# A change to a kernel

A Trainium2 kernel in raw Bass. Each change is traced through the code before it is run; then its result is given, and at the end why.

## The inputs

From the reference program:

~~~python
kernel_name = 'mk_flamingo_gated_d1_seqx_r8_f49a71'
~~~

The reference program's inputs, by name, type and shape:

~~~text
x: float32 [32, 64, 128]
ctx_1024: float32 [32, 64, 128]
g_xattn: float32 [1]
g_ffn: float32 [1]
L0_xattn_wq: float32 [128, 128]
L0_xattn_bq: float32 [128]
L0_xattn_wk: float32 [128, 128]
L0_xattn_bk: float32 [128]
L0_xattn_wv: float32 [128, 128]
L0_xattn_bv: float32 [128]
L0_xattn_wo: float32 [128, 128]
L0_xattn_bo: float32 [128]
L0_ffn_Wr: float32 [128, 8]
L0_ffn_br: float32 [8]
L0_ffn_Wg: float32 [8, 128, 512]
L0_ffn_Wu: float32 [8, 128, 512]
L0_ffn_Wd: float32 [8, 512, 128]
~~~

## The kernel

This version passes the check below. Parts that the changes do not touch are left out, as marked.

~~~python
from contextlib import ExitStack, contextmanager
import concourse.bass as bass
from concourse import mybir
ALU = mybir.AluOpType
ACT = mybir.ActivationFunctionType
AX = mybir.AxisListType
F32 = mybir.dt.float32
F16 = mybir.dt.float16
BF16 = mybir.dt.bfloat16
I32 = mybir.dt.int32
P = 128
NEG = -1.0e30
EPS = 1.0e-5
class LoopChain:
    def __init__(self, eng, chain, steps, turns):
        self.eng, self.chain, self.steps, self.turns = eng, chain, steps, turns
        self.snap = eng.snap
    @contextmanager
    def Fori(self, start, end):
        with self.eng.Fori(start, end) as i:
            self.chain.turn(i - start, self.steps)
            yield i
        self.chain.end(self.turns)
class Chain:
    def __init__(self, eng, sem):
        self.eng, self.sem, self.base, self.n, self.steps = eng, sem, 0, 0, 0
    def __call__(self, instruction):
        instruction.then_inc(self.sem, 1)
        self.n += 1
        self.eng.wait_ge(self.sem, self.base + self.n)
    def turn(self, i, steps):
        self.start, self.steps = self.n, steps
        self.base = self.eng.snap(i * steps)
    def end(self, turns):
        assert self.n - self.start == self.steps, (self.n - self.start, self.steps)
        self.base, self.n = 0, self.start + self.steps * turns
def flamingo_gated_block(nc, x, ctx_in, g_xattn, g_ffn, wq, bq, wk, bk, wv, bv, wo, bo, Wr, br, Wg, Wu, Wd, out):
    B, T, D = x.shape
    E, _, H = Wg.shape
    HEADS = 16
    HD = D // HEADS
    SCALE = HD ** -0.5
    N = B * T
    NT = N // P
    NQ = NT // 4
    RS4 = 4
    HC = H // P
    K = 2
    FT = (N * K) // P + E - 1
    TRASH = E * N
    XROWS = TRASH + (FT - N * K // P) * P
    R6 = 6
    XW = 2 * D + 2
    assert (T, D, HD, HC, NQ, E, FT) == (64, P, 8, 4, 4, 8, 39)
    x_t = x.rearrange("(t b) q c -> (b q) t c", b=2)
    c_t = ctx_in.rearrange("(t b) q c -> (b q) t c", b=2)
    out_t = out.rearrange("(t b) q c -> (b q) t c", b=2)
    with ExitStack() as ctx:
        def sb(name, shape, dt):
            return ctx.enter_context(nc.sbuf_tensor(name, shape, dt))
        def sem(name):
            return ctx.enter_context(nc.semaphore(name))
        def dram(name, shape, dt):
            return nc.dram_tensor(name, shape, dt, kind="Internal").ap()
# ... lines 65 to 67 left out
        X = sb("X", [P, NT, D], F32)
        C = sb("C", [P, NT, D], F32)
        XN = sb("XN", [P, 2, 4, D], F32)
        xT = sb("xT", [P, 2, 512], F32)
        cT = sb("cT", [P, 2, 512], F32)
        QKX = sb("QKX", [P, 2 * K * 4 * XW], F16)
        QK = QKX[:, 0:4096].rearrange("p (a n h t) -> p a n h t", a=2, n=2, h=2)
# ... lines 75 to 80 left out
        WO = sb("WO", [P, D], F32)
# ... lines 82 to 99 left out
        before = sb("before", [P, P], BF16)
        ones_b = sb("ones_b", [P, P], BF16)
        QE = sb("QE", [P, RS4, 8, 4, 64], F16)
        KS = sb("KS", [P, RS4, 4, P], F16)
        VB = sb("VB", [P, NT, HEADS, 36], F16)
        VW = HEADS * 36
        VR = sb("VR", [P, 4, VW], F16)
        VBf = VB[:, :, :, :].rearrange("p t h w -> p (t h w)")
        MX = sb("MX", [P, 2, 8, 2], F32)
        P32 = sb("P32", [P, 2, 512], F32)
        PH = sb("PH", [P, 2, 1024], F16)
        PL = sb("PL", [P, 2, 1024], F16)
        SM = sb("SM", [P, 8, 18], F32)
        RS = sb("RS", [P, 8, 2], F32)
        YA = VB[:, :, :, :].rearrange("p t h w -> p (t h w)")[:, 0:NT * K * D * 2].bitcast(F32)\
# ... lines 115 to 120 left out
        nt = sb("nt", [P, NT], F32)
        X2 = C
        O = sb("O", [P, 2, D], F32)
        OT = xT[:, 0, 0:2 * P].rearrange("p (a n) -> p a n", a=2)
# ... lines 125 to 128 left out
        XHL = [XHLa[:, 0], XHLa[:, 1], XHLb[:, 0], XHLb[:, 1]]
# ... lines 130 to 142 left out
        runs = sb("runs", [P, E], F32)
        gw = sb("gw", [P, NT, K], F32)
        cnt_i = sb("cnt_i", [1, E], I32)
        cnt_f = sb("cnt_f", [1, E], F32)
# ... lines 147 to 156 left out
        WS = sb("WS", [P, 2, 3, 512], F32)
        EW = 4 * H + 2 * D * HC
        WE = sb("WE", [P, E * EW], F16)
        XG = sb("XG", [P, R6, XW], F16)
        XGT = sb("XGT", [P, 2, 2, P], F16)
        QEf = QE[:, :, :, :, :].rearrange("p a r g t -> p (a r g t)").bitcast(F32)
        SG = QEf[:, 0:2 * H].rearrange("p (a n) -> p a n", a=2)
        HF = QEf[:, 2 * H:4 * H].rearrange("p (a n) -> p a n", a=2)
        HH = sb("HH", [P, 2, 2, H], F16)
        HT = sb("HT", [P, 2, 2, H], F16)
        YS = sb("YS", [P, R6, D], F32)
        bank = [ctx.enter_context(nc.psum_tensor(f"bank{i}", [P, 512], F32)) for i in range(8)]
        def down_half(e, k):
            w = WE[:, bass.ds(e * EW + 4 * H, 2 * D * HC)]
            return w.rearrange("p (h k n) -> p k h n", h=HC, k=2)[:, k]
        parts_k = parts[:, 0:4].rearrange("t c (d r g) k -> t r (c d) (g k)", r=4, g=4)
        parts_q = parts[:, 3:6].rearrange("t c (d r g) k -> t r (c d) (g k)", r=4, g=4)
        s_weights = sem("s_weights")
        s_x = [sem(f"s_x_in{i}") for i in range(NQ)]
        s_c = [sem(f"s_c_in{i}") for i in range(NQ)]
        s_pool = sem("s_pool")
        s_turns = sem("s_turns")
# ... lines 179 to 187 left out
        s_dve = sem("s_dve")
# ... lines 189 to 244 left out
        s_ysent = [sem(f"s_ysent{i}") for i in range(R6)]
        s_ya = [sem(f"s_ya{i}") for i in range(4)]
        s_pool_sum = sem("s_pool_sum")
        s_weighed = sem("s_weighed")
        s_fin = sem("s_fin")
        s_fin_pool = sem("s_fin_pool")
        s_out = sem("s_out")
        N_CONST = 14
        BATCHES = ((0, 1), (2, 3))
        N_W = 4 + 2 + 6
        block = ctx.enter_context(nc.Block())
        def experts(eng, ffn_step, bases=None):
            load = bases or (lambda first, n, turn: None)
            load(0, 2, 0)
            ffn_step(0, 0, 0, True, False, False)
            ffn_step(1, 1, 0, True, True, False)
            with eng.Fori(0, R6) as turn:
                i = eng.snap(turn * R6)
                load(i, R6 + 2, turn)
                for u in range(2, 2 + R6):
                    ffn_step(i + u, u, i, True, True, True)
            load(FT - 3, 3, R6)
            ffn_step(FT - 1, 2, R6 * R6, "last", True, True)
            ffn_step(FT, 3, R6 * R6, False, True, True)
            ffn_step(FT + 1, 4, R6 * R6, False, False, True)
        def attention(eng, lead, follow):
            def steps(t0, i):
                for u in range(4):
                    if not isinstance(t0, int) or t0 + u + 2 < NT:
                        lead(t0 + u + 2, (u + 2) % 4, i + (u + 2) // 4)
                    follow(t0 + u, u, i)
            lead(0, 0, 0)
            lead(1, 1, 0)
            steps(0, 0)
            with eng.Fori(1, NQ - 1) as i:
                steps(eng.snap(4 * i), i)
            steps(NT - 4, NQ - 1)
        def load_expert(eng, e, par):
            eng.dma_start(WS[:, par, 0, :], Wg[bass.ds(e, 1)].rearrange("o d h -> (o d) h")).then_inc(s_ws[par], 16)
            eng.dma_start(WS[:, par, 1, :], Wu[bass.ds(e, 1)].rearrange("o d h -> (o d) h")).then_inc(s_ws[par], 16)
            eng.dma_start(WS[:, par, 2, :].rearrange("p (c n) -> p c n", c=HC),
                          Wd[bass.ds(e, 1)].rearrange("o (c p) n -> p (o c) n", p=P)).then_inc(s_ws[par], 16)
        OCOL = 288
# ... lines 288 to 290 left out
        RKC = [8 * E, 0]
        def tiles(quarters):
            return slice(4 * quarters[0], 4 * quarters[-1] + 4)
        @block.sync
        def _(sp):
            for n, w in enumerate((wq, wk, wv, wo)):
                sp.dma_start(w_nat[:, n, :], w).then_inc(s_weights, 16)
            for t in range(NQ):
                sp.dma_start(X[:, 4 * t:4 * t + 4, :], x_t[:, 4 * t:4 * t + 4, :]).then_inc(s_x[t], 16)
            for t in range(NQ):
                sp.dma_start(C[:, 4 * t:4 * t + 4, :], c_t[:, 4 * t:4 * t + 4, :]).then_inc(s_c[t], 16)
            def write_parts(t, par):
                sp.wait_ge(s_lo, 3 * t + 2)
                for c, (q_half, k_half) in enumerate(((0, 0), (0, 1), (1, 0))):
                    for n, half in enumerate((q_half, k_half)):
                        sp.dma_start(parts[4 * t:4 * t + 4, 3 * (1 - n) + c].rearrange("t p k -> p t k"),
                                     QK[:, par, n, half, :].rearrange("p (t k) -> p t k", t=4)).then_inc(s_parts[par], 16)
            def load_stack(t, u):
                for r in range(4):
                    rows = slice(32 * r, 32 * r + 24)
                    sp.dma_start(QE[rows, u, :, r, :],
                                 parts_q[bass.ds(t, 1), r].rearrange("t p (a q) -> (t p) a q", q=64)).then_inc(s_stack[u], 16)
                sp.dma_start(KS[:, u, :, :].rearrange("p g k -> p (g k)"),
                             parts_k[bass.ds(t, 1)].rearrange("t r p k -> (t r) p k")).then_inc(s_stack[u], 16)
            sp.wait_ge(s_dconsts, 3)
            write_parts(0, 0)
            sp.wait_ge(s_parts[0], 96)
            for u in range(RS4):
                load_stack(u, u)
                if u + 1 < NQ:
                    write_parts(u + 1, (u + 1) % 2)
            for p_ in (0, 1):
                sp.wait_ge(s_parts[p_], 2 * 96)
            sp.wait_ge(s_consts, N_CONST)
            r_fill = routed.rearrange("(n p m) w -> n p m w", p=P, m=15)
            def fill_rows(n):
                sp.dma_start(r_fill[bass.ds(n, 1)].rearrange("o p m w -> (o p) m w"),
                             fill[:, :].unsqueeze(1).to_broadcast([P, 15, XW])).then_inc(s_fill, 16)
            with sp.Fori(0, NQ - 1) as i:
                for u in range(RS4):
                    sp.wait_ge(s_st[1], 4 * i + u + 1)
                    load_stack(4 * i + u + 4, u)
                    if u < 3:
                        fill_rows(3 * i + u)
            sp.wait_ge(s_fill, 16 * r_fill.shape[0])
            sp.wait_ge(s_sent, 16 * K * NT)
            sp.wait_ge(s_table, 2)
            def load_rows(j, u):
                row = sp.value_load(tile_row[0:1, bass.ds(j, 1)], min_val=0, max_val=XROWS - P)
                sp.dma_start(XG[:, u, :], routed[bass.ds(row, P), :]).then_inc(s_xg[u], 16)
            for j in range(R6):
                load_rows(j, j)
            with sp.Fori(1, 6) as i:
                for u in range(R6):
                    sp.wait_ge(s_ysent[u], i * 16)
                    load_rows(R6 * i + u, u)
            for u in range(FT - 6 * R6):
                sp.wait_ge(s_ysent[u], 6 * 16)
                load_rows(6 * R6 + u, u)
            for u in range(R6):
                sp.wait_ge(s_ysent[u], 16 * (7 if u < FT - 6 * R6 else 6))
            r_out = expert_out[0:N * K, :].rearrange("(t p k) n -> p t (k n)", p=P, k=K)
            for q in (0, 3, 1, 2):
                sp.dma_start(YA[:, 4 * q:4 * q + 4, :], r_out[:, 4 * q:4 * q + 4, :]).then_inc(s_ya[q], 16)
            for q in range(NQ):
                if q < NQ - 1:
                    sp.wait_ge(s_fin, q + 1)
                else:
                    sp.wait_ge(s_fin_pool, 1)
                sp.dma_start(out_t[:, 4 * q:4 * q + 4, :], X2[:, 4 * q:4 * q + 4, :]).then_inc(s_out, 16)
            sp.wait_ge(s_out, 16 * NQ)
        @block.gpsimd
        def _(pool):
            const = Chain(pool, s_consts)
            pool.memset(ident[:, :], 0.0).then_inc(s_pool, 1)
            pool.wait_ge(s_pool, 1)
            def diagonal(t):
                const(pool.affine_select(out=t[:, :], in_=t[:, :], compare_op=ALU.not_equal, fill=1.0,
                                         base=0, pattern=[[-1, P]], channel_multiplier=1))
            diagonal(ident)
            pool.memset(VB[:, :, :, :].rearrange("p t h w -> p (t h w)").bitcast(F32), 0.0)
            pool.memset(ident16[:, :], 0.0)
            pool.memset(identb[:, :], 0.0)
            pool.memset(mask_q[:, :], 0.0)
            pool.memset(shift_w[:, :, :], 0.0)
            pool.memset(shift_m[:, :, :], 0.0)
            pool.memset(before[:, :], 1.0)
            pool.memset(ones_b[:, :], 1.0)
            pool.memset(fill[:, :].bitcast(F32), 0.0).then_inc(s_pool, 1)
            pool.wait_ge(s_pool, 2)
            for t in (ident16, identb):
                diagonal(t)
            for r in (0, 1):
                m = mask_q[64 * r:64 * r + 64, :]
                const(pool.affine_select(out=m, in_=m, compare_op=ALU.is_ge, fill=NEG,
                                   base=0, pattern=[[-1, 64]], channel_multiplier=1))
            m = shift_w[0:64, :, :].rearrange("p v (b k) -> p (v b) k", b=2)
            const(pool.affine_select(out=m, in_=m, compare_op=ALU.is_ge, fill=NEG,
                               base=0, pattern=[[0, 16], [-1, 64]], channel_multiplier=1))
            m = shift_w[64:80, :, :].rearrange("p v (b k) -> p v b k", b=2)
            const(pool.affine_select(out=m, in_=m, compare_op=ALU.not_equal, fill=1.0,
                               base=0, pattern=[[-2, 8], [-1, 2], [0, 64]], channel_multiplier=1))
            m = shift_m[0:64, :, :].rearrange("p a (b k) -> p (a b) k", b=2)
            const(pool.affine_select(out=m, in_=m, compare_op=ALU.not_equal, fill=1.0,
                               base=0, pattern=[[0, 4], [-1, 64]], channel_multiplier=1))
            const(pool.affine_select(out=before[:, :], in_=before[:, :], compare_op=ALU.is_gt, fill=0.0,
                               base=0, pattern=[[1, P]], channel_multiplier=-1))
            const(pool.memset(VB[0:64, :, :, 8:9], 1.0))
            const(pool.memset(VB[64:P, :, :, 17:18], 1.0))
            const(pool.iota(eint[:, :], pattern=[[1, E]], channel_multiplier=0))
            const(pool.iota(jint[:, :], pattern=[[1, FT]], channel_multiplier=0))
            const(pool.memset(fill[:, 2 * D:XW].bitcast(I32), N * K))
            def low_halves(i, par):
                e = 2 * i + par
                pool.wait_ge(s_wh[par], i + 1)
                g_hi, u_lo = WE[:, bass.ds(e * EW, 2 * H)], WE[:, bass.ds(e * EW + 2 * H, 2 * H)]
                pool.tensor_tensor(u_lo, WS[:, par, 0:2, :].rearrange("p k n -> p (k n)"), g_hi, ALU.subtract)
                pool.tensor_tensor(down_half(e, 1),
                                   WS[:, par, 2, :].rearrange("p (h n) -> p h n", h=HC),
                                   down_half(e, 0),
                                   ALU.subtract).then_inc(s_wl[par], 1)
            def lead(t, u, i):
                pass
            def follow(t, u, i):
                if u % 2 and not (isinstance(t, int) and t == NT - 1):
                    low_halves(i, u // 2)
                    if not (isinstance(i, int) and i == NQ - 1):
                        pool.wait_ge(s_wl[u // 2], i + 1)
                        load_expert(pool, 2 * i + u // 2 + 2, u // 2)
# ... lines 420 to 423 left out
            ids = Chain(pool, s_ids)
            for q in range(NQ):
                ids(pool.iota(XHL[q][:, :, :, 2 * D:XW].bitcast(I32).rearrange("p k t o -> p k (t o)"),
                              pattern=[[1, K], [K * P, 4]], base=4 * K * P * q, channel_multiplier=K))
            attention(pool, lead, follow)
            pool.wait_ge(s_fill, 16 * 9)
            for n, quarters in enumerate(BATCHES):
                pool.wait_ge(s_pos, n + 1)
                for q in quarters:
                    pool.wait_ge(s_xhl, q + 1)
                    for k in range(K):
                        for j in range(4):
                            t = 4 * q + j
                            pool.indirect_dma_start(
                                out=routed[:, :], out_offset=bass.IndirectOffsetOnAxis(ap=pos[:, k, t:t + 1], axis=0),
                                in_=XHL[q][:, k, j, :], in_offset=None).then_inc(s_sent, 16)
            low_halves(NQ - 1, 1)
            last_row = pool.to_reg(N * K - 1)
            def scatter(j, u):
                pool.wait_ge(s_table, 2)
                pool.wait_ge(s_yev, j + 1)
                pool.sem_inc(s_turns, 1)
                pool.indirect_dma_start(
                    out=expert_out[:, :],
                    out_offset=bass.IndirectOffsetOnAxis(ap=XG[:, u, 2 * D:XW].bitcast(I32), axis=0),
                    in_=YS[:, u, :], in_offset=None,
                    bounds_check=last_row, oob_is_err=False).then_inc(s_ysent[u], 16)
# ... lines 451 to 455 left out
            sums = Chain(pool, s_pool_sum)
            quarter = slice(4 * (NQ - 1), 4 * NQ)
            for k in range(K):
                pool.wait_ge(s_weighed, k + 1)
                last = pool.tensor_tensor(X2[:, quarter, :], X2[:, quarter, :], YA[:, quarter, D * k:D * k + D], ALU.add)
                if k == 0:
                    sums(last)
            last.then_inc(s_fin_pool, 1)
        @block.scalar
        def _(act):
# ... lines 466 to 485 left out
            def rsqrt(v_ready, n, done, ts):
                act.wait_ge(v_ready, n)
                step(act.activation(lnv[:, ts], ve[:, ts], ACT.Ln))
                act.activation(r0[:, ts], lnv[:, ts], ACT.Exp, scale=-0.5).then_inc(done, 1)
            rsqrt(s_var, 1, s_rs, slice(0, NT))
            act.wait_ge(s_bias, 1)
            for t in range(NQ):
                par = t % 2
                act.wait_ge(s_tr, 2 * t + 1)
# ... lines 495 to 506 left out
                for b in (0, 1):
                    rows = slice(64 * b, 64 * b + 64)
                    v = act.activation(VB[rows, 4 * t:4 * t + 4, :, 9 * b:9 * b + 8],
                                       bank[6 + par][rows, :].rearrange("p (t h d) -> p t h d", t=4, d=HD), ACT.Copy)
                v.then_inc(s_hi, 1)
            def output_out(t, u):
                act.wait_ge(s_ot, t + 1)
                turned = bank[6][0:64, P:3 * P].rearrange("p (b r q) -> p r b q", b=2, r=2)
                for r in (0, 1):
                    last = act.activation(OT[64 * r:64 * r + 64, u % 2, :].rearrange("p (b q) -> p b q", b=2),
                                          turned[:, r], ACT.Copy)
                last.then_inc(s_otev, 1)
            def normed_out(q):
                act.wait_ge(s_x2t, q + 1)
                act.activation(XN2T[:, q % 2, :], xt_bank[q][:, :], ACT.Copy).then_inc(s_x2ev, 1)
            def weights_high(i, par):
                act.wait_ge(s_ws[par], 48 * (i + 1))
                act.activation(WE[:, bass.ds((2 * i + par) * EW, 2 * H)],
                               WS[:, par, 0:2, :].rearrange("p k n -> p (k n)"), ACT.Copy)
                act.activation(down_half(2 * i + par, 0),
                               WS[:, par, 2, :].rearrange("p (h n) -> p h n", h=HC), ACT.Copy).then_inc(s_wh[par], 1)
            def values(t, u):
                act.activation(VR[:, u, :], VBf[:, bass.ds(t * VW, VW)], ACT.Copy)
            def shift(u):
                act.activation(shift_m[64:80, u % 2, :], bank[6][0:16, 0:P], ACT.Copy, scale=-1.0).then_inc(s_shift, 1)
            def lead(t, u, i):
                if isinstance(t, int) and t == 1:
                    act.wait_ge(s_mt, 1)
                    shift(0)
                    act.wait_ge(s_lo, 3 * NQ)
                    values(0, 0)
            def follow(t, u, i):
                end = t if isinstance(t, int) else 2
                later = end > 0
                if end == NT - 2:
                    normed_out(1)
                for gp in (0, 1):
                    act.wait_ge(s_st[gp], t + 1)
                    if later:
                        act.wait_ge(s_pl[gp], t)
                    act.activation(P32[:, gp, :], bank[2 + gp][:, :], ACT.Exp).then_inc(s_exp[gp], 1)
                    act.wait_ge(s_exp[gp], t + 1)
                    act.activation(PH[:, u % 2, 512 * gp:512 * gp + 512], P32[:, gp, :], ACT.Copy).then_inc(s_ph[gp], 1)
                    if gp == 0 and end >= 2:
                        output_out(t - 2, u)
                if not (isinstance(t, int) and t == NT - 1):
                    shift(u + 1)
                    values(t + 1, (u + 1) % 4)
                if u % 2 and end != NT - 1:
                    weights_high(i, u // 2)
                if end == NT - 4:
                    rsqrt(s_rv, 1, s_rrs, tiles(BATCHES[0]))
                if end == NT - 3:
                    normed_out(0)
            attention(act, lead, follow)
            output_out(NT - 2, 0)
            output_out(NT - 1, 1)
            rsqrt(s_rv, 2, s_rrs, tiles(BATCHES[1]))
            weights_high(NQ - 1, 1)
            act.wait_ge(s_gin, 1)
            act.activation(m2[:, tiles(BATCHES[0])], m2[:, tiles(BATCHES[0])], ACT.Exp).then_inc(s_gexp, 1)
            for q in BATCHES[1]:
                normed_out(q)
            act.wait_ge(s_gin, 2)
            act.activation(m2[:, tiles(BATCHES[1])], m2[:, tiles(BATCHES[1])], ACT.Exp).then_inc(s_gexp, 1)
            def silu(s, p):
                act.wait_ge(s_gu, s + 1)
                act.activation(SG[:, p, :], bank[p][:, :], ACT.Silu).then_inc(s_silu, 1)
            def high(s, p):
                act.wait_ge(s_h, s + 1)
                act.activation(HH[:, p, 0, :], HF[:, p, :], ACT.Copy).then_inc(s_hh, 1)
            def hidden_out(p, k):
                return act.activation(HT[:, p, k, :], bank[4 + p][:, :].bitcast(F16)[:, H * k:H * k + H], ACT.Copy)
            def ffn_step(s, u, i, gu, th, dn):
                if gu:
                    silu(s, u % 2)
                if th:
                    act.wait_ge(s_ht, s + 1)
                    hidden_out((u + 1) % 2, 0)
                if gu:
                    high(s, u % 2)
                if th:
                    hidden_out((u + 1) % 2, 1).then_inc(s_htev, 1)
            experts(act, ffn_step)
            for q in (NQ - 1, NQ - 2):
                act.wait_ge(s_ya[q], 16)
                for k in range(K):
                    for t in range(4 * q, 4 * q + 4):
                        part = YA[:, t, D * k:D * k + D]
                        last = act.activation(part, part, ACT.Copy, scale=gw[:, t, k:k + 1])
                    last.then_inc(s_weighed, 1)
        @block.tensor
        def _(pe):
            def mm(o, a, b, start, stop=False):
                return pe.matmul(o, a, b, start=start, stop=stop, skip_group_check=True)
            pe.wait_ge(s_consts, 1)
            pe.wait_ge(s_weights, 16 * N_W)
            for n in range(4):
                tr = pe.transpose(bank[n][:, 0:P], w_nat[:, n, :], ident[:, :])
            tr.then_inc(s_wt, 1)
            pe.wait_ge(s_wperm, 1)
            pe.transpose(bank[4][:, 0:P], woP[:, :], ident[:, :]).then_inc(s_wt, 1)
            pe.wait_ge(s_wperm, 2)
            for n in (0, 1):
                pe.transpose(bank[6][:, n:n + 1], b_row[:, n, :], ident[0:1, 0:1])
            pe.wait_ge(s_wev, 4)
            mm(bank[5][:, 0:P], bvb[:, :], woT[:, :], True, True).then_inc(s_wt, 1)
            pe.wait_ge(s_wev, 5)
            pe.wait_ge(s_bias, 1)
            for t in range(NQ):
                par = t % 2
                pe.wait_ge(s_c[t], 16)
                pe.wait_ge(s_trev, 2 * t)
                for j in range(4):
                    tr = pe.transpose(bank[1][:, P * j:P * j + P], C[:, 4 * t + j, :], ident[:, :])
                tr.then_inc(s_tr, 1)
                pe.wait_ge(s_xn, t + 1)
                for j in range(4):
                    tr = pe.transpose(bank[0][:, P * j:P * j + P], XN[:, par, j, :], ident[:, :])
                tr.then_inc(s_tr, 1)
                if t >= 2:
                    pe.wait_ge(s_lo, 3 * (t - 1))
                pe.wait_ge(s_trev, 2 * t + 1)
                mm(bank[4 + par][:, :], wkT[:, :], cT[:, par, :], True, True).then_inc(s_qkv, 1)
                pe.wait_ge(s_trev, 2 * t + 2)
                mm(bank[2 + par][:, :], wqT[:, :], xT[:, par, :], True, True).then_inc(s_qkv, 1)
                for j in range(4):
                    v = mm(bank[6 + par][:, P * j:P * j + P], cT[:, par, P * j:P * j + P], wvT[:, :], j == 0, True)
                v.then_inc(s_qkv, 1)
            pe.wait_ge(s_consts, N_CONST)
            def turn_output(t, u):
                for b in (0, 1):
                    at = P + P * b
                    tr = pe.transpose(bank[6][0:64, at:at + P], O[:, u % 2, 64 * b:64 * b + 64], ident[:, :])
                tr.then_inc(s_ot, 1)
            def project(t, u):
                pe.wait_ge(s_otev, t + 1)
                mm(bank[4 + u % 2][:, OCOL:OCOL + P], OT[:, u % 2, :], WO[:, :], True, True).then_inc(s_op, 1)
            def turn_normed(q):
                pe.wait_ge(s_xn2, q + 1)
                if q == 1:
                    pe.wait_ge(s_x2ev, q)
                for j in range(4):
                    tr = pe.transpose(xt_bank[q][:, P * j:P * j + P], XN2[:, 4 * q + j, :], ident[:, :])
                tr.then_inc(s_x2t, 1)
            def route(n, q):
                pe.wait_ge(s_x2ev, q + 1 if n else BATCHES[n][-1] + 1)
                for j in range(4):
                    at = E * (4 * (q % 2) + j)
                    lgm = mm(lg_bank[n][:, at:at + E], XN2T[:, q % 2, P * j:P * j + P], wr_sb[:, :], at == 0, True)
                lgm.then_inc(s_lg, 1)
            def count(n):
                pe.wait_ge(s_oh, n + 1)
                ts = tiles(BATCHES[n])
                end = ts.stop + (ts.stop == NT)
                at = lambda t: RKC[n] + E * (t - ts.start)
                mm(rk_bank[n][:, at(ts.start):at(ts.stop)], before[:, :], ohb[:, ts, :].rearrange("p t e -> p (t e)"), n == 1)
                for i in range(end - 1):
                    first = max(i + 1, ts.start)
                    rk = mm(rk_bank[n][:, at(first):at(end)], ones_b[:, :],
                            ohb[:, i, :].unsqueeze(1).to_broadcast([P, end - first, E]), False, True)
                rk.then_inc(s_rk, 1)
            def max_rows(u):
                pe.transpose(bank[6][0:16, 0:P], MX[:, u % 2, :, :].rearrange("p v b -> p (v b)"), ident[:, :])\
                  .then_inc(s_mt, 1)
            def lead(t, u, i):
# ... lines 673 to 676 left out
                for b in (0, 1):
                    toks = slice(64 * b, 64 * b + 64)
                    mm(bank[b][:, :], identb[:, :], mask_q[:, :].unsqueeze(1).to_broadcast([P, 8, 64]), True)
                    for rp in (0, 1):
# ... lines 681 to 686 left out
                if isinstance(t, int) and t == 1:
                    pe.wait_ge(s_lo, 3 * (NQ - 1))
                    max_rows(0)
            def products(t, u):
# ... lines 691 to 702 left out
            def follow(t, u, i):
                pe.wait_ge(s_shift, t + 1)
                end = t if isinstance(t, int) else 2
                if end == NT - 2:
                    pe.wait_ge(s_max, NT)
# ... lines 708 to 711 left out
                if end == 0:
                    pe.wait_ge(s_lo, 3 * NQ)
                for gp in (0, 1):
                    if gp == 1 and end >= 2:
# ... lines 716 to 723 left out
                    for g2 in (0, 1):
                        for b in (0, 1):
                            toks = slice(64 * b, 64 * b + 64)
                            st = mm(bank[2 + gp][64 * b:64 * b + 64, 256 * g2:256 * g2 + 256],
                                    KS[:, u, 2 * gp + g2, toks],
# ... lines 729 to 754 left out
            def rows_in(u, i, done):
                pe.wait_ge(s_xg[u % R6], arrived[u // R6])
                for k in (0, 1):
                    tr = pe.transpose(bank[6][:, :].bitcast(F16)[:, P * k:P * k + P], XG[:, u % R6, P * k:P * k + P],
                                      ident16[:, :])
                tr.then_inc(done, 1)
            arrived = {}
            base = {}
            def load_bases(first, n, turn):
                for ahead in (0, 1):
                    count = 16 * (turn + 1 + ahead)
                    arrived[ahead] = count if isinstance(turn, int) else pe.snap(count)
                _, values = nc.values_load_multi_w_load_instructions(
                    tile_base[0:1, bass.ds(first, n)], engines=(mybir.EngineType.PE,), min_val=0, max_val=(E - 1) * EW,
                    skip_runtime_bounds_check_because="the table holds min(expert, E - 1) * EW")
                base.update(enumerate(values))
            def gate_up(s, u):
                p = u % 2
                pe.wait_ge(s_xtev, s + 1)
                for n, (half, w) in enumerate(((0, 0), (0, 1), (1, 0))):
                    for gu in (0, 1):
                        g = mm(bank[2 * gu + p][:, :], XGT[:, p, half, :],
                               WE[:, bass.ds(base[u] + (2 * H * w + H * gu), H)], n == 0, n == 2)
                g.then_inc(s_gu, 1)
            def hidden_rows(s, u):
                p = u % 2
                pe.wait_ge(s_hl, s + 2)
                for k in (0, 1):
                    for hc in range(HC):
                        at = H * k + P * hc
                        tr = pe.transpose(bank[4 + p][:, :].bitcast(F16)[:, at:at + P], HH[:, p, k, P * hc:P * hc + P],
                                          ident16[:, :])
                tr.then_inc(s_ht, 1)
            def down(s, u):
                p = u % 2
                pe.wait_ge(s_htev, s + 3)
                for hc in range(HC):
                    at = base[u] + (4 * H + 2 * D * hc)
                    mm(bank[7][:, 0:256], HT[:, p, 0, P * hc:P * hc + P], WE[:, bass.ds(at, 2 * D)], hc == 0)
                    y = mm(bank[7][:, 0:P], HT[:, p, 1, P * hc:P * hc + P], WE[:, bass.ds(at, D)], False, hc == HC - 1)
                y.then_inc(s_y, 1)
            def ffn_step(s, u, i, gu, th, dn):
                if gu:
                    gate_up(s, u)
                if gu and gu != "last":
                    rows_in(u + 1, i, s_xt)
                if th:
                    hidden_rows(s - 1, u - 1)
                if dn and not th:
                    pe.wait_ge(s_yev, FT - 1)
                if dn:
                    down(s - 2, u - 2)
# ... lines 807 to 813 left out
        def _(dve):
# ... lines 815 to 819 left out
            def norm_stats(src, q):
                for t in range(4 * q, 4 * q + 4):
                    last = dve.bn_stats(stats[:, t, :], src[:, t, :])
                step(last)
            def norm_var(ts, ready):
                for t in range(ts.start, ts.stop):
                    last = dve.bn_aggr(mv[:, t, :], stats[:, t, :])
                step(last)
                dve.tensor_scalar(ve[:, ts], mv[:, ts, 1], EPS, None, ALU.add).then_inc(ready, 1)
            def norm_scale(ts, estimate, n):
                dve.wait_ge(estimate, n)
                step(dve.tensor_tensor(nt[:, ts], r0[:, ts], r0[:, ts], ALU.mult))
                step(dve.tensor_tensor(nt[:, ts], nt[:, ts], ve[:, ts], ALU.mult))
                step(dve.tensor_scalar(nt[:, ts], nt[:, ts], -0.5, 1.5, ALU.mult, ALU.add))
                step(dve.tensor_tensor(nt[:, ts], nt[:, ts], r0[:, ts], ALU.mult))
            def norm_apply(dst, src, q, done):
                for j in range(4):
                    t = 4 * q + j
                    last = dve.tensor_scalar(dst[:, j, :], src[:, t, :], mv[:, t, 0:1], nt[:, t:t + 1],
                                             ALU.subtract, ALU.mult)
                last.then_inc(done, 1)
            dve.wait_ge(s_weights, 16 * N_W)
            dve.tensor_copy(woP[:, :].rearrange("o (r g d) -> o r g d", r=2, d=HD),
                            w_nat[:, 3, :].rearrange("o (g r d) -> o r g d", r=2, d=HD)).then_inc(s_wperm, 1)
            for n, scale in enumerate((SCALE, 1.0)):
                dve.tensor_scalar(b_row[:, n, :].rearrange("o (d r g) -> o g r d", d=HD, r=4),
                                  b_nat[:, n, :].rearrange("o (g r d) -> o g r d", d=HD, r=4), scale, None, ALU.mult)
            dve.tensor_scalar(bvb[:, :], ones_f[:, :], bv_c[:, 0:1], None, ALU.mult).then_inc(s_wperm, 1)
            for t in range(NQ):
                dve.wait_ge(s_x[t], 16)
                norm_stats(X, t)
            norm_var(slice(0, NT), s_var)
            dve.wait_ge(s_wt, 3)
            dve.tensor_copy(b_col[:, :], bank[6][:, 0:2])
            dve.tensor_tensor(bias_row[:, :], bank[5][:, 0:P], bo_b[:, :], ALU.add).then_inc(s_bias, 1)
            dve.wait_ge(s_bias, 1)
            norm_scale(slice(0, NT), s_rs, 1)
            norm_apply(XN[:, 0, :, :], X, 0, s_xn)
            dve.memset(QE[:, :, :, :, :].rearrange("p a r g t -> p (a r g t)").bitcast(F32), 0.0).then_inc(s_dconsts, 1)
            dve.memset(KS[:, :, :, :].rearrange("p a g t -> p (a g t)").bitcast(F32), 0.0).then_inc(s_dconsts, 1)
            norm_apply(XN[:, 1, :, :], X, 1, s_xn)
            def low(t):
                par = t % 2
                for i, n in enumerate((1, 0)):
                    dve.wait_ge(s_hi, 3 * t + i + 1)
                    dve.scalar_tensor_tensor(out=QK[:, par, n, 1, :], in0=bank[2 + 2 * n + par][:, :],
                                             scalar=b_col[:, n:n + 1], in1=QK[:, par, n, 0, :],
                                             op0=ALU.add, op1=ALU.subtract).then_inc(s_lo, 1)
                dve.wait_ge(s_hi, 3 * t + 3)
                dve.wait_ge(s_consts, N_CONST)
                for b in (0, 1):
                    rows = slice(64 * b, 64 * b + 64)
                    last = dve.tensor_tensor(VB[rows, 4 * t:4 * t + 4, :, 18 + 9 * b:26 + 9 * b],
                                             bank[6 + par][rows, :].rearrange("p (t h d) -> p t h d", t=4, d=HD),
                                             VB[rows, 4 * t:4 * t + 4, :, 9 * b:9 * b + 8], ALU.subtract)
                last.then_inc(s_lo, 1)
            low(0)
            norm_apply(XN[:, 0, :, :], X, 2, s_xn)
            low(1)
            norm_apply(XN[:, 1, :, :], X, 3, s_xn)
            dve.wait_ge(s_xn, NQ)
            low(2)
            dve.wait_ge(s_tanh, 1)
            step(dve.tensor_scalar(bias_row[:, :], bias_row[:, :], tg[:, 0:1], None, ALU.mult))
            step(dve.tensor_tensor(X[:, :, :], X[:, :, :], bias_row[:, :].unsqueeze(1).to_broadcast([P, NT, D]), ALU.add))
            low(3)
            dve.tensor_copy(jrow[:, :], jint[:, :])
            dve.tensor_scalar(tie[:, :], eint[:, :], -1.0, float(E), ALU.mult, ALU.add)
            step(dve.tensor_scalar(ebase[:, :], eint[:, :], float(N), None, ALU.mult))
            X2f, Xf = (v[:, :, :].rearrange("p t n -> p (t n)") for v in (X2, X))
            statsf = stats[:, :, :].rearrange("p t n -> p (t n)")
            def after_attention(t, u):
                dve.wait_ge(s_op, t + 1)
                at = bass.ds(t * P, P)
                dve.scalar_tensor_tensor(out=X2f[:, at], in0=bank[4 + u % 2][:, OCOL:OCOL + P],
                                         scalar=tg[:, 0:1], in1=Xf[:, at], op0=ALU.mult, op1=ALU.add).then_inc(s_x2, 1)
                dve.wait_ge(s_x2, t + 1)
                dve.bn_stats(statsf[:, bass.ds(t * 6, 6)], X2f[:, at]).then_inc(s_stats, 1)
            def first_of(oh, vals, top, ts):
                n = ts.stop - ts.start
                b = lambda v: v[:, ts].unsqueeze(2).to_broadcast([P, n, E])
                step(dve.tensor_reduce(top[:, ts], vals[:, ts, :], AX.X, ALU.max))
                step(dve.tensor_tensor(oh[:, ts, :], vals[:, ts, :], b(top), ALU.is_equal))
                step(dve.tensor_tensor(oh[:, ts, :], oh[:, ts, :], tie[:, :].unsqueeze(1).to_broadcast([P, n, E]), ALU.mult))
                step(dve.tensor_reduce(tm[:, ts], oh[:, ts, :], AX.X, ALU.max))
                step(dve.tensor_tensor(oh[:, ts, :], oh[:, ts, :], b(tm), ALU.is_equal))
            def expert_rows(q):
                t4 = tiles((q,))
                step(dve.tensor_copy(XHL[q][:, 0, :, 0:D], XN2[:, t4, :]))
                step(dve.tensor_tensor(XHL[q][:, 0, :, D:2 * D], XN2[:, t4, :], XHL[q][:, 0, :, 0:D], ALU.subtract))
                dve.tensor_copy(XHL[q][:, 1, :, 0:2 * D], XHL[q][:, 0, :, 0:2 * D]).then_inc(s_xhl, 1)
            def choose(n):
                ts = tiles(BATCHES[n])
                nt_ = ts.stop - ts.start
                dve.wait_ge(s_lg, BATCHES[n][-1] + 1)
                step(dve.tensor_tensor(lg[:, ts, :], lg_bank[n][:, 0:E * nt_].rearrange("p (t e) -> p t e", e=E),
                                       br_b[:, :].unsqueeze(1).to_broadcast([P, nt_, E]), ALU.add))
                first_of(oh1, lg, m1, ts)
                step(dve.scalar_tensor_tensor(out=le[:, ts, :], in0=oh1[:, ts, :], scalar=NEG, in1=lg[:, ts, :],
                                              op0=ALU.mult, op1=ALU.add))
                first_of(oh2, le, m2, ts)
                dve.tensor_tensor(ohb[:, ts, :], oh1[:, ts, :], oh2[:, ts, :], ALU.add).then_inc(s_oh, 1)
                dve.tensor_tensor(m2[:, ts], m2[:, ts], m1[:, ts], ALU.subtract).then_inc(s_gin, 1)
            def places(n):
                ts = tiles(BATCHES[n])
                nt_ = ts.stop - ts.start
                dve.wait_ge(s_rk, n + 1)
                step(dve.tensor_tensor(rank[:, ts, :], rk_bank[n][:, RKC[n]:RKC[n] + E * nt_].rearrange("p (t e) -> p t e", e=E),
                                       ebase[:, :].unsqueeze(1).to_broadcast([P, nt_, E]), ALU.add))
                for k, o in enumerate((oh1, oh2)):
                    step(dve.tensor_tensor(le[:, ts, :], o[:, ts, :], rank[:, ts, :], ALU.mult))
                    step(dve.tensor_reduce(posf[:, k, ts], le[:, ts, :], AX.X, ALU.add))
                if ts.stop == NT:
                    step(dve.tensor_copy(runs[:, :], rk_bank[n][:, E * nt_:E * nt_ + E]))
                dve.tensor_copy(pos[:, :, ts], posf[:, :, ts]).then_inc(s_pos, 1)
            def gate_weights(n):
                ts = tiles(BATCHES[n])
                dve.wait_ge(s_gexp, n + 1)
                step(dve.tensor_scalar(m1[:, ts], m2[:, ts], 1.0, None, ALU.add))
                step(dve.reciprocal(m1[:, ts], m1[:, ts]))
                step(dve.tensor_scalar(gw[:, ts, 0], m1[:, ts], tg[:, 1:2], None, ALU.mult))
                step(dve.tensor_tensor(gw[:, ts, 1], m2[:, ts], gw[:, ts, 0], ALU.mult))
            def lead(t, u, i):
                for b in (0, 1):
                    dve.wait_ge(s_sc[b], t + 1)
                    last = dve.tensor_reduce(MX[:, u % 2, :, b], bank[b][:, :].rearrange("p (v k) -> p v k", k=64),
                                             AX.X, ALU.max)
                last.then_inc(s_max, 1)
            def normalise(t, u):
                dve.wait_ge(s_pv, t + 1)
                pv = bank[4 + u % 2][:, 0:288].rearrange("p (v w) -> p v w", w=36)
                step(dve.tensor_reduce(SM[:, :, :], pv.rearrange("p v (k w) -> p v w k", k=2), AX.X, ALU.add))
                sm = SM[:, :, :].rearrange("p v (b w) -> p v b w", b=2)
                step(dve.reciprocal(RS[:, :, :], sm[:, :, :, 8]))
                dve.tensor_tensor(O[:, u % 2, :].rearrange("p (b v d) -> p v b d", b=2, d=HD),
                                  sm[:, :, :, 0:8], RS[:, :, :].unsqueeze(3).to_broadcast([P, 8, 2, HD]),
                                  ALU.mult).then_inc(s_o, 1)
            def follow(t, u, i):
                end = t if isinstance(t, int) else 2
                if end == NT - 4:
                    dve.wait_ge(s_stats, tiles(BATCHES[0]).stop)
                    norm_var(tiles(BATCHES[0]), s_rv)
                if end == NT - 3:
                    norm_scale(tiles(BATCHES[0]), s_rrs, 1)
                    norm_apply(XN2[:, 0:4, :], X2, 0, s_xn2)
                if end == NT - 1:
                    dve.wait_ge(s_xn2, 2)
                    expert_rows(0)
                for gp in (0, 1):
                    half = slice(512 * gp, 512 * gp + 512)
                    dve.wait_ge(s_ph[gp], t + 1)
                    dve.tensor_tensor(PL[:, u % 2, half], P32[:, gp, :], PH[:, u % 2, half], ALU.subtract).then_inc(s_pl[gp], 1)
# ... lines 972 to 977 left out
                if end == NT - 3:
                    norm_apply(XN2[:, 4:8, :], X2, 1, s_xn2)
                if end == NT - 2:
                    choose(0)
# ... lines 982 to 984 left out
            dve.wait_ge(s_o, NT - 1)
            normalise(NT - 1, 1)
            after_attention(NT - 2, 0)
            after_attention(NT - 1, 1)
            dve.wait_ge(s_stats, NT)
            norm_var(tiles(BATCHES[1]), s_rv)
            expert_rows(1)
            norm_scale(tiles(BATCHES[1]), s_rrs, 2)
            for q in BATCHES[1]:
                norm_apply(XN2[:, 4 * q:4 * q + 4, :], X2, q, s_xn2)
            dve.wait_ge(s_xn2, NQ)
            dve.wait_ge(s_ids, NQ)
            expert_rows(2)
            expert_rows(3)
            choose(1)
            places(1)
            gate_weights(0)
            gate_weights(1)
            one = lambda v: v[0:1, :]
            step(dve.tensor_scalar(cnt_i[:, :], one(runs), float(P - 1), None, ALU.add))
            step(dve.tensor_scalar(cnt_i[:, :], cnt_i[:, :], 7, None, ALU.logical_shift_right))
            step(dve.tensor_copy(cnt_f[:, :], cnt_i[:, :]))
            step(dve.tensor_tensor_scan(tiles_to[:, :], ones_f[0:1, 0:E], cnt_f[:, :], 0.0, ALU.mult, ALU.add))
            jb = jrow[:, :].unsqueeze(2).to_broadcast([1, FT, E])
            eb = lambda v: v[:, :].unsqueeze(1).to_broadcast([1, FT, E])
            step(dve.tensor_tensor(jge[:, :, :], jb, eb(tiles_to), ALU.is_ge))
            step(dve.tensor_reduce(jex[:, :], jge[:, :, :], AX.X, ALU.add))
            step(dve.tensor_tensor(jge[:, :, :], jge[:, :, :], eb(cnt_f), ALU.mult))
            step(dve.tensor_reduce(jbk[:, :], jge[:, :, :], AX.X, ALU.add))
            step(dve.tensor_tensor(jbk[:, :], jrow[:, :], jbk[:, :], ALU.subtract))
            step(dve.tensor_scalar(jbk[:, :], jbk[:, :], float(P), None, ALU.mult))
            dve.scalar_tensor_tensor(out=tile_row[:, 0:FT], in0=jex[:, :], scalar=float(N), in1=jbk[:, :],
                                     op0=ALU.mult, op1=ALU.add).then_inc(s_table, 1)
            dve.tensor_scalar(tile_base[:, 0:FT], jex[:, :], float(E - 1), float(EW), ALU.min, ALU.mult).then_inc(s_table, 1)
            def rows_out(u):
                dve.tensor_copy(XGT[:, u % 2, :, :].rearrange("p k n -> p (k n)"), bank[6][:, :].bitcast(F16)[:, 0:256])\
                   .then_inc(s_xtev, 1)
            def ffn_step(s, u, i, gu, th, dn):
                p = u % 2
                if gu and gu != "last":
                    dve.wait_ge(s_xt, s + 1)
                    rows_out(u + 1)
                if gu:
                    dve.wait_ge(s_silu, s + 1)
                    dve.tensor_tensor(HF[:, p, :], SG[:, p, :], bank[2 + p][:, :], ALU.mult).then_inc(s_h, 1)
                if dn:
                    dve.wait_ge(s_y, s + 1)
                    dve.tensor_reduce(YS[:, (u - 2) % R6, :], bank[7][:, 0:2 * P].rearrange("p (k n) -> p n k", k=2),
                                      AX.X, ALU.add).then_inc(s_yev, 1)
                if gu:
                    dve.wait_ge(s_hh, s + 1)
                    dve.tensor_tensor(HH[:, p, 1, :], HF[:, p, :], HH[:, p, 0, :], ALU.subtract).then_inc(s_hl, 1)
            dve.wait_ge(s_xt0, 1)
            rows_out(0)
            experts(dve, ffn_step)
            for q in range(NQ - 2):
                dve.wait_ge(s_ya[q], 16)
                for k in range(K):
                    for t in range(4 * q, 4 * q + 4):
                        last = dve.scalar_tensor_tensor(out=X2[:, t, :], in0=YA[:, t, D * k:D * k + D],
                                                        scalar=gw[:, t, k:k + 1], in1=X2[:, t, :],
                                                        op0=ALU.mult, op1=ALU.add)
                    if k == 0:
                        step(last)
                last.then_inc(s_fin, 1)
            quarter = slice(4 * (NQ - 2), 4 * (NQ - 1))
            for k in range(K):
                dve.wait_ge(s_weighed, K + k + 1)
                last = dve.tensor_tensor(X2[:, quarter, :], X2[:, quarter, :], YA[:, quarter, D * k:D * k + D], ALU.add)
                if k == 0:
                    step(last)
            last.then_inc(s_fin, 1)
_INS = ['x', 'ctx_1024', 'g_xattn', 'g_ffn', 'L0_xattn_wq', 'L0_xattn_bq', 'L0_xattn_wk', 'L0_xattn_bk', 'L0_xattn_wv',
        'L0_xattn_bv', 'L0_xattn_wo', 'L0_xattn_bo', 'L0_ffn_Wr', 'L0_ffn_br', 'L0_ffn_Wg', 'L0_ffn_Wu', 'L0_ffn_Wd']
def kernel(**inputs):
    import numpy as _np
    import concourse.bacc as _bacc
    from concourse import mybir as _mybir
    from concourse.bass_utils import run_bass_kernel_spmd as _run
    nc = _bacc.Bacc("TRN2", target_bir_lowering=False, num_devices=1)
    arrays, args = {}, []
    for name in _INS:
        a = _np.ascontiguousarray(inputs[name])
        arrays[f"in_{name}_dram"] = a
        args.append(nc.dram_tensor(f"in_{name}_dram", a.shape, _mybir.dt.from_np(a.dtype), kind="ExternalInput").ap())
    shape = inputs["x"].shape
    out = nc.dram_tensor("out_0_dram", shape, _mybir.dt.float32, kind="ExternalOutput").ap()
    flamingo_gated_block(nc, *args, out)
    r = _run(nc, [arrays], core_ids=[0])
    return r.results[0]["out_0_dram"]
~~~

## The check

Each version is built for the chip and then run in the instruction-level simulator with its race detector on. The run must end, and the outputs must be finite and agree with the reference within bounds. A version can fail by a data race, a semaphore race, a deadlock, NaN or inf, wrong values, a read of memory that it has not written, or a refusal by the build. The simulator fills memory that was never written with NaN and refuses most reads of bytes that still belong to an earlier tile.

## Change 1, to the kernel above

~~~diff
--- before.py
+++ after.py
@@ -352,11 +352,11 @@
             r_out = expert_out[0:N * K, :].rearrange("(t p k) n -> p t (k n)", p=P, k=K)
             for q in (0, 3, 1, 2):
                 sp.dma_start(YA[:, 4 * q:4 * q + 4, :], r_out[:, 4 * q:4 * q + 4, :]).then_inc(s_ya[q], 16)
-            for q in range(NQ):
-                if q < NQ - 1:
+            for q in (0, 1, 3, 2):
+                if q == NQ - 1:
+                    sp.wait_ge(s_fin_pool, 1)
+                else:
                     sp.wait_ge(s_fin, q + 1)
-                else:
-                    sp.wait_ge(s_fin_pool, 1)
                 sp.dma_start(out_t[:, 4 * q:4 * q + 4, :], X2[:, 4 * q:4 * q + 4, :]).then_inc(s_out, 16)
             sp.wait_ge(s_out, 16 * NQ)
         @block.gpsimd
@@ -588,9 +588,9 @@
                 if th:
                     hidden_out((u + 1) % 2, 1).then_inc(s_htev, 1)
             experts(act, ffn_step)
-            for q in (NQ - 1, NQ - 2):
+            for q, choices in ((NQ - 1, (0, 1)), (NQ - 2, (1,))):
                 act.wait_ge(s_ya[q], 16)
-                for k in range(K):
+                for k in choices:
                     for t in range(4 * q, 4 * q + 4):
                         part = YA[:, t, D * k:D * k + D]
                         last = act.activation(part, part, ACT.Copy, scale=gw[:, t, k:k + 1])
@@ -1037,22 +1037,22 @@
             dve.wait_ge(s_xt0, 1)
             rows_out(0)
             experts(dve, ffn_step)
+            def add_weighed(q, k):
+                for t in range(4 * q, 4 * q + 4):
+                    last = dve.scalar_tensor_tensor(out=X2[:, t, :], in0=YA[:, t, D * k:D * k + D],
+                                                    scalar=gw[:, t, k:k + 1], in1=X2[:, t, :],
+                                                    op0=ALU.mult, op1=ALU.add)
+                return last
             for q in range(NQ - 2):
                 dve.wait_ge(s_ya[q], 16)
-                for k in range(K):
-                    for t in range(4 * q, 4 * q + 4):
-                        last = dve.scalar_tensor_tensor(out=X2[:, t, :], in0=YA[:, t, D * k:D * k + D],
-                                                        scalar=gw[:, t, k:k + 1], in1=X2[:, t, :],
-                                                        op0=ALU.mult, op1=ALU.add)
-                    if k == 0:
-                        step(last)
-                last.then_inc(s_fin, 1)
-            quarter = slice(4 * (NQ - 2), 4 * (NQ - 1))
-            for k in range(K):
-                dve.wait_ge(s_weighed, K + k + 1)
-                last = dve.tensor_tensor(X2[:, quarter, :], X2[:, quarter, :], YA[:, quarter, D * k:D * k + D], ALU.add)
-                if k == 0:
-                    step(last)
+                step(add_weighed(q, 0))
+                add_weighed(q, 1).then_inc(s_fin, 1)
+            q = NQ - 2
+            dve.wait_ge(s_ya[q], 16)
+            step(add_weighed(q, 0))
+            dve.wait_ge(s_weighed, K + 1)
+            quarter = slice(4 * q, 4 * q + 4)
+            last = dve.tensor_tensor(X2[:, quarter, :], X2[:, quarter, :], YA[:, quarter, D:2 * D], ALU.add)
             last.then_inc(s_fin, 1)
 _INS = ['x', 'ctx_1024', 'g_xattn', 'g_ffn', 'L0_xattn_wq', 'L0_xattn_bq', 'L0_xattn_wk', 'L0_xattn_bk', 'L0_xattn_wv',
         'L0_xattn_bv', 'L0_xattn_wo', 'L0_xattn_bo', 'L0_ffn_Wr', 'L0_ffn_br', 'L0_ffn_Wg', 'L0_ffn_Wu', 'L0_ffn_Wd']
~~~

### Trace

1. The diff, hunk by hunk.
- SP output loop: order 0, 1, 2, 3 becomes 0, 1, 3, 2; quarter 3 waits `s_fin_pool` 1, the others `s_fin` q+1. Touches X2, out, s_out.
- ACT tail: quarter 3 scales k = 0 and 1, quarter 2 scales only k = 1. Touches YA, gw, s_weighed.
- DVE tail: a helper `add_weighed`; quarters 0 and 1 as before; quarter 2 takes k = 0 through `scalar_tensor_tensor` on raw YA and k = 1 through an add of the scaled YA. Touches YA, X2, gw, s_ya[2], s_weighed, s_fin and the `step` chain.

2. SP loop by hand. q=0 waits s_fin>=1, q=1 waits s_fin>=2, q=3 waits s_fin_pool>=1, q=2 waits s_fin>=3. DVE increments s_fin at the end of quarters 0, 1 and 2, so the total is 3. Pool increments s_fin_pool once, on the k=1 add of quarter 3. Four DMAs each add 16 to s_out, and `sp.wait_ge(s_out, 16 * NQ)` asks for 64. Could the new order form a cycle? Pool's final add depends on ACT and s_ya[3]; DVE's quarter 2 depends on s_ya[2] and ACT. None of them waits for s_out or for SP's output DMAs, and all four YA loads are issued before this loop. The order is free of cycles.

3. ACT increments of s_weighed. The increment sits inside the k loop after the t loop: `last.then_inc(s_weighed, 1)`. Trip q=3, k=0: 1. Trip q=3, k=1: 2. Trip q=2, k=1: 3. The total is 3, where it was 4. Pool waits `k + 1`, that is 1 and 2, which match quarter 3. DVE waits `K + 1` = 3, which is the only quarter-2 increment. The old first quarter-2 wait was also K+0+1 = 3, then for k=0; now 3 stands for k=1. The count agrees with the new meaning, and only ACT increments this semaphore in the printed lines.

4. Does s_weighed 3 cover all four ACT writes of quarter 2, k=1? Only the fourth activation (t=11) carries the increment. The Trainium skill describes ScalarE's queue as strict FIFO, with an increment attached to an engine instruction firing on completion. Tiles t=8..10 precede t=11 on that queue. The unchanged quarter-3 path uses the same grouping. Values 1 and 2 also come from the same queue, in order, so 3 cannot be reached before the quarter-3 instructions.

5. Do ACT and DVE now collide in YA quarter 2? ACT reads and writes `YA[:, t, D * k:D * k + D]` for k=1, t=8..11: columns 128..255 of each 256-wide row. DVE's `add_weighed(2, 0)` reads columns 0..127 of the same t. In bytes within a row, ACT owns 512..1023 and DVE reads 0..511. These are disjoint, and YA is viewed as F32 with NT*K*D*2 F16 elements = 16*2*128 F32 values, so the row is 256 wide. ACT no longer writes columns 0..127 of quarter 2, so DVE's raw read is not double scaled. The final DVE add reads `D:2 * D`, columns 128..255, after s_weighed 3. No overlap remains unordered.

6. Who writes YA quarter 2 before DVE reads it? SP's DMA `YA[:, 4 * q:4 * q + 4, :]` with s_ya[2] += 16. The old DVE code had no s_ya[2] wait, relying on s_weighed. The new code has `dve.wait_ge(s_ya[q], 16)` with q = 2. `s_ya` has four entries, one DMA each, so 16 means all data landed. ACT waits the same semaphore at 16 before its k=1 scaling; two engines waiting on one value is fine since nothing clears it.

7. The DVE chain on X2. `step` is defined in left-out lines; its uses elsewhere take one instruction and put the following dependent instructions after it, and the change keeps that form: `step(add_weighed(q, 0))` receives the last of four instructions. Quarters 0 and 1: four adds k=0, step, four adds k=1, then s_fin. That is the old instruction stream exactly. Quarter 2: four adds k=0 to X2 tiles 8..11, step, then one add over `slice(8, 12)`. The read after write of X2 on the same engine is separated by the step.
Does `step` carry a count that must match a total? In the tail the old calls were 2 in the loop and 1 after it: 3. The new calls are 2 + 1 = 3. The tail lies after `experts`, so a loop chain's `end` assert is unaffected either way.

8. Gate values. `gw` is DVE's own product from `gate_weights`, whose last writes go through `step`; DVE reads `gw[:, t, 0:1]` for t=8..11, written by `gate_weights(1)` over `tiles((2, 3))` = 8..15. ACT's reads of gw are a subset of those before. X2 quarter 2 (alias C) was last written by `after_attention` and read by norm_apply, on DVE itself, long before.

9. Legality. `scalar_tensor_tensor` with in0 YA [P,128] F32, scalar [P,1] F32, in1 and out X2 in SBUF is the form already used for quarters 0 and 1. Both SBUF inputs start at partition 0, so the Trainium skill's rule about inputs in different quadrants is met. `tensor_tensor` on [P,4,128] keeps the old operands. The Python name `q` is reassigned after the loop; `add_weighed` takes q as a parameter, and no later DVE closure runs. `last` is set by `tensor_tensor`. `choices` yields k values for ACT, with `last` set in each t loop.

10. Pool on quarter 3. It reads X2 tiles 12..15 and YA 12..15 after s_weighed 1 and 2, and never touches quarter 2. DVE in the tail touches X2 0..11 only. The output DMA of quarter 2 follows s_fin 3, whose increment is on the last add. Output quarter 3 follows s_fin_pool.

11. Numbers. Quarter 2 becomes (X2 + YA0*gw0) + YA1*gw1, the same sum in the same order with fp32 engines; any rounding difference is tiny against the bounds.

12. Weighing. The riskiest new access is DVE's raw read of YA columns 0..127 in quarter 2 beside ACT's in-place scaling. It is closed by `dve.wait_ge(s_ya[q], 16)` for arrival and by `(NQ - 2, (1,))`, which leaves ACT only columns 128..255. Counts 1, 2, 3 of s_weighed match all waits. `step` is partly hidden, but its use is unchanged in number and form. The forecast is a pass.

Verdict before the run: it passes the check (chance of passing: 96 in 100).

### Result

The version passed the check.

## Why change 1 passed

A near version failed with a data race:

~~~text
RaceCondition: Single-core race (core 0)
READ(C) without proper synchronization with prior op WRITE(C) which is DVE instruction #519, but this READ is only synchronized with DVE instructions through #518.
Prior Instruction I-3987 : DVE TensorTensor wait:S[s_weighed]>=3 out=[dt.float32@C_set+1024:[[2048, 128], [1, 512]]] in=[dt.float32@C_set+1024:[[2048, 128], [1, 512]], dt.float32@VB_set+2176:[[4608, 128], [256, 4], [1, 128]]] op=AluOpType.add  update:S[s_fin]++1
[cut]
~~~

From that version to this one:

~~~diff
--- before.py
+++ after.py
@@ -1055,11 +1055,4 @@
             last = dve.tensor_tensor(X2[:, quarter, :], X2[:, quarter, :], YA[:, quarter, D:2 * D], ALU.add)
             last.then_inc(s_fin, 1)
-            quarter = slice(4 * (NQ - 2), 4 * (NQ - 1))
-            for k in range(K):
-                dve.wait_ge(s_weighed, K + k + 1)
-                last = dve.tensor_tensor(X2[:, quarter, :], X2[:, quarter, :], YA[:, quarter, D * k:D * k + D], ALU.add)
-                if k == 0:
-                    step(last)
-            last.then_inc(s_fin, 1)
 _INS = ['x', 'ctx_1024', 'g_xattn', 'g_ffn', 'L0_xattn_wq', 'L0_xattn_bq', 'L0_xattn_wk', 'L0_xattn_bk', 'L0_xattn_wv',
         'L0_xattn_bv', 'L0_xattn_wo', 'L0_xattn_bo', 'L0_ffn_Wr', 'L0_ffn_br', 'L0_ffn_Wg', 'L0_ffn_Wu', 'L0_ffn_Wd']
~~~

The weakest place is the hand-over of X2 quarter 2. DVE adds k = 0, then k = 1 over the same four tiles, then releases them to SP. `step(add_weighed(q, 0))` stands between the adds, `dve.wait_ge(s_weighed, K + 1)` orders the k = 1 add after ACT's scaling, and `last.then_inc(s_fin, 1)` gives SP its third count. Nothing on DVE touches those tiles afterwards.

The near version kept the old block behind this. Its message names the new add as the writer: `s_weighed>=3`, C_set+1024 (tile 8 times 128) and VB_set+2176 (8 times 256, plus 128: the k = 1 half), with an `s_fin` increment. The reader is cut off. It is likely the left-over k = 0 add, which reads the same X2 quarter after `dve.wait_ge(s_weighed, K + k + 1)`, again 3 and already met, so it is ordered only through #518. SP, by contrast, waits `s_fin` 3, which #519 itself supplies.

The deciding rule, from the message and the Trainium skill's VectorE page: queue order does not make a same-engine read after write safe. By the code, the left-over block would also wait for `s_weighed` 4 where ACT now gives only 3, and before that would add the unscaled k = 0 half of quarter 2 again (not run).

On a chip. No chip run of this version is shown, and a pass in the simulator leaves that open.

The trace in hindsight. The forecast was right. Steps 3, 5 and 7 decided it: the `s_weighed` counts 1, 2, 3, the disjoint halves of YA, and the `step` between the two X2 adds. Recounted: ACT increments three times; 16*2*128 F32 values make 256 per tile row, and the message's stride [256, 4] and offset 2176 confirm it; `step` is called three times in both tails. Step 7 rested on the left-out definition of `step`; the pass settles for the simulator that it orders the two adds. The trace did not single out that the last X2 write of quarter 2 has no later DVE reader, which is the point the near version breaks.

To carry over. When an accumulation tail is rewritten, check that the old block is gone: a leftover add on the same buffer reads the last write without a completion wait, and its semaphore counts may already be met or never come.
